# A change to a kernel

A Trainium2 kernel in raw Bass. Each change is traced through the code before it is run; then its result is given, and at the end why.

## The kernel

This version passes the check below. Parts that the changes do not touch are left out, as marked.

~~~python
from contextlib import ExitStack
import concourse.bass as bass
from concourse import mybir
ALU = mybir.AluOpType
ACT = mybir.ActivationFunctionType
F32 = mybir.dt.float32
F16 = mybir.dt.float16
I32 = mybir.dt.int32
AX_X = mybir.AxisListType.X
P = 128
B = 4
S = 256
T = 2
C = 512
CD = 96
KT = C // P
# ... lines 17 to 19 left out
FF = 4
# ... lines 21 to 26 left out
SEL0 = 64
SEL1 = 96
VW = DH1 + 1
# ... lines 30 to 35 stand in the diff
        "ident": 3.46, "down0": 0.76, "q1_ln": 5.19, "q1_xn": 5.34, "q1_xT": 1.66, "q1": 9.34, "k1": 2.61,
        "bounce": 9.52, "sT": 0.08, "oT": (4.08, 0.82), "aT": (3.6, 0.93), "y0": (3.23, 1.35), "v0": (4.7, 1.22),
        "k0": (-3.25, 0.76), "q0_ln": -6.62, "q0_xn": -1.88, "q0_xT": -0.3, "q0": (0.99, 0.95), "v1": 0.3,
        "zeros": -0.77, "wipe": -3.06, "init": (1.9, 2.63), "stack": 2.57, "rows": 3.42},
# ... lines 40 to 48 left out
SHIFTED = {
# ... lines 50 to 117 left out
    (7, 'send'): 24.75, (7, 'shares'): 16.74, (7, 'slope'): 9.45, (7, 'split'): (-0.51, 1.6), (7, 'stack'): 4.54,
    (7, 'stage'): (1.81, 1.72), (7, 'up0'): (-2.99, 0.88), (7, 'v1'): 0.87, (7, 'y0'): (-2.38, 1.92),
    (7, 'y1'): 9.74}
REST = [(0.12, 'oT1', 3, 0), (0.72, 'oT1', 3, 1), (1.17, 'aT1', 3), (1.4, 'h1', 3), (1.55, 'y1', 3),
# ... lines 122 to 129 stand in the diff
        heads = H0 if it < B else H1
        if place >= heads:
            it, place = it + 1, place - heads
        placed.append((it, place, len(placed), step))
# ... lines 134 to 145 left out
    for it in range(2 * B):
# ... lines 147 to 149 left out
        def step(name, *what, n=0):
            place = SHIFTED.get((it, name), at[name])
# ... lines 152 to 220 left out
        if it == 2 * B - 2:
# ... lines 222 to 226 left out
            for q in range(GROUPS):
                step("gT", "gT", 0, q, n=q)
    order = [what for _, _, _, what in sorted(placed)]
    placed = []
    for k in range(2 * SLOTS):
# ... lines 232 to 238 stand in the diff
                ("xT", "q1", b), ("q1", b), ("y1", b), ("ln", "ex", b), ("xn", "ex", b), ("xT", "ex", b), ("logits", b)]
        at = [order.index(what) for what in turn]
        assert at == sorted(at), turn
    return order
# ... lines 243 to 248 left out
def tokens(put, b, n):
# ... lines 250 to 253 left out
def build(nc, t, out):
    ctx = ExitStack()
    with ctx:
        def sb(name, shape, dt=F32):
            return ctx.enter_context(nc.sbuf_tensor(name, shape, dt))
        def sem(name):
            return ctx.enter_context(nc.semaphore(name))
        def sems(name, n):
            return [sem(f"{name}{i}") for i in range(n)]
        ident = sb("ident", [P, P])
        x_sb = sb("x_sb", [P, B * T, P])
        cT = sb("cT", [CD, 2, B * C], F16)
# ... lines 266 to 291 left out
        qS = sb("qS", [P, 2, H1, S], F16)
        kx = sb("kx", [P, 2, M0, C], F16)
        qx = sb("qx", [P, 2, M0, S], F16)
        v0 = sb("v0", [P, 2, KT, H0 * DH0])
        VR = VW * H1 + 32 - VW
        v1 = v0[:, 0, :, :].rearrange("p k n -> p (k n)")[:, 0:2 * KT * VR].rearrange("p (b k n) -> p b k n", b=2, k=KT)
        stage = v0[:, 1, 0:2, :]
        probs = sb("probs", [P, 8, KT * S])
        raw = probs[:, 0:2, :].rearrange("p a b -> p (a b)")[:, 0:B * KT * CD].rearrange("p (c d) -> p c d", d=CD)
        wc_in = probs[0:CD, 2:4, :].rearrange("p a b -> p (a b)")[:, 0:2 * H0 * DH0 + 2 * P]
        xn = sb("xn", [P, 2, T, P])
        xT = sb("xT", [P, 2, S])
        late = kS[:, 0, :, :].rearrange("p h n -> p (h n)").bitcast(F32)
        room = kx[:, :, :, :].rearrange("p s m n -> p (s m n)").bitcast(F32)
        at = [0]
        def part(n, dt=F32):
            n = -(-n * (2 if dt is F16 else 4) // 4)
            at[0] += n
            v = room[:, at[0] - n:at[0]]
            return v if dt is F32 else v.bitcast(dt)
        xe = qx[:, :, :, :].rearrange("p s m n -> p (s m n)").bitcast(F32).rearrange("p (t n) -> p t n", n=P)
# ... lines 313 to 327 left out
        lg = part(9 * NT * E).rearrange("p (i t e) -> p i t e", i=9, t=NT)
        mask = part(NT * E, F16).rearrange("p (t e) -> p t e", e=E)
        tiles_of = part(4 * E).rearrange("p (i e) -> p i e", e=E)
        turn = part(SLOTS)
# ... lines 332 to 344 stand in the diff
        fixed = [v.rearrange("p (i n) -> p i n", n=FF * S) for v in (
            kS[:, 1, :, :].rearrange("p h n -> p (h n)").bitcast(F32), region[:, 16384:24576].bitcast(F32))]
        warm_in = qx[:, 0, 0:2, :].rearrange("p m n -> p (m n)")
        psums = sb("psums", [P, 4, S])
        mrow = sb("mrow", [4, S], F16)
        sg = probs[:, 0, :].rearrange("p (a b) -> p a b", a=2)
        hp = probs[:, 1, :].rearrange("p (a b) -> p a b", a=2)
# ... lines 352 to 365 stand in the diff
        ld_wk0, ld_w0, ld_wc, ld_w1, ld_w2 = (sem(f"ld_{n}") for n in ("wk0", "w0", "wc", "w1", "w2"))
        wc_hi, wc_split, c_hi = sem("wc_hi"), sem("wc_split"), sem("c_hi")
        ld_stage = sems("ld_stage", 2)
        stage_free = sem("stage_free")
        stack_copied = sem("stack_copied")
        warm_set = sem("warm_set")
        const_pe, zero_kb, stack_init = sem("const_pe"), sem("zero_kb"), sem("stack_init")
        misc_full = sems("misc_full", 4)
        misc_free = sems("misc_free", 4)
        ln_var, ln_rstd, ln_xn = sem("ln_var"), sem("ln_rstd"), sem("ln_xn")
        k_hi, q_hi = sem("k_hi"), sem("q_hi")
        kA_landed, qA_landed = sems("kA_landed", 2), sems("qA_landed", 2)
        kB_landed, qB_landed = sem("kB_landed"), sem("qB_landed")
        kS_landed, qS_landed = sems("kS_landed", 2), sems("qS_landed", 2)
        k_bounced, q_bounced = sem("k_bounced"), sem("q_bounced")
        rows_set = sem("rows_set")
        sc_full, sc_free = sems("sc_full", 2), sems("sc_free", 2)
        sums_set = sem("sums_set")
        av_done, o_free = sem("av_done"), sem("o_free")
        f0b1_set, breaks, nodes, hidden = sem("f0b1_set"), sem("breaks"), sem("nodes"), sem("hidden")
        gate_dif, gate_exp, ex_kept = sem("gate_dif"), sem("gate_exp"), sem("ex_kept")
        mask_set, slots_set, experts_set = sem("mask_set"), sem("slots_set"), sem("experts_set")
        zeroed, sent, taken_hi = sem("zeroed"), sem("sent"), sem("taken_hi")
        ld_taken = sems("ld_taken", GROUPS)
        gu_full, sg_done, hp_done, hT_full, hh_done, hl_done = (sem(n) for n in ("gu_full", "sg_done", "hp_done", "hT_full", "hh_done", "hl_done"))
# ... lines 391 to 396 stand in the diff
        order = schedule()
        norms = [tuple(at) for kind, *at in order if kind == "ln"]
        misc = {}
        ring = {"short": False, 0: 0, 1: 0, 2: 0, 3: 0}
        def misc_take(pe, key):
            bank = len(misc) % 4 if not ring["short"] else 2 + len(misc) % 2
            ring[bank] += 1
            use = ring[bank]
            if use > 1:
                pe.wait_ge(misc_free[bank], use - 1)
            misc[key] = (bank, use)
            return p_misc[:, bank, :], misc_full[bank]
        def misc_wait(eng, key):
            bank, use = misc[key]
            eng.wait_ge(misc_full[bank], use)
            return p_misc[:, bank, :], misc_free[bank]
        def misc_done(eng, key):
# ... lines 414 to 419 stand in the diff
            return b * 2 + g if layer == 0 else B * 2 + b * 4 + g
        @block.tensor
        def _(pe):
            def transposes(key, parts):
                ps, full = misc_take(pe, key)
                at = 0
                for src in parts:
                    k, m = src.shape
                    last = pe.transpose(ps[0:m, at:at + k], src, ident[0:k, 0:k])
                    at += k
                last.then_inc(full, 1)
            def context(b):
# ... lines 432 to 436 left out
            def warm(n):
# ... lines 438 to 440 left out
            def keys0(b, m):
# ... lines 442 to 445 left out
                ps, full = misc_take(pe, ("k0", b, m))
                for i, (ws, cs) in enumerate(((0, 0), (1, 0), (0, 1))):
                    last = pe.matmul(ps, wc[:, ws, m * P:(m + 1) * P], cT[:, cs, b * C:(b + 1) * C], start=(i == 0), stop=(i == 2))
                last.then_inc(full, 1)
            def values0(b, kt):
                if b == 0 and kt == 0:
                    pe.wait_ge(wc_split, 2)
                ps, full = misc_take(pe, ("v0", b, kt))
                for i, (cs, ws) in enumerate(((0, 0), (0, 1), (1, 0))):
                    last = pe.matmul(ps, cT[:, cs, b * C + kt * P:b * C + (kt + 1) * P], wc[:, ws, H0 * DH0:2 * H0 * DH0],
                                     start=(i == 0), stop=(i == 2))
                last.then_inc(full, 1)
# ... lines 458 to 464 stand in the diff
                    pe.wait_ge(ld_w0, 16)
                misc_done(pe, ("xT", "q0", b))
                ps, full = misc_take(pe, ("q0", b, i))
# ... lines 468 to 470 left out
                last.then_inc(full, 1)
            def maxima(layer, b, h):
# ... lines 473 to 483 left out
                for i in range(T):
                    ps, full = misc_take(pe, ("max", layer, b, h, i))
                    pe.matmul(ps, q[:, i * P:(i + 1) * P], k, start=True, stop=True).then_inc(full, 1)
            def rows(layer, b, g):
# ... lines 488 to 491 left out
            def scores(layer, b, h):
# ... lines 493 to 552 left out
            def project0(b, i):
# ... lines 554 to 556 left out
                ps, full = misc_take(pe, ("y0", b, i))
# ... lines 558 to 560 left out
            def up0(b, i):
                n = norms.index(("f", b))
                misc_done(pe, ("xT", "f", b))
                ps, full = misc_take(pe, ("h0", b, i))
# ... lines 565 to 568 left out
            def down0(b):
                pe.wait_ge(hidden, b + 1)
                ps, full = misc_take(pe, ("z0", b))
# ... lines 572 to 576 left out
                last.then_inc(full, 1)
            def keys1(b):
                if b == 0:
                    pe.wait_ge(ld_w2, 16 * 9)
                ps, full = misc_take(pe, ("k1", b))
# ... lines 582 to 584 left out
                last.then_inc(full, 1)
            def values1(b):
                ps, full = misc_take(pe, ("v1", b))
# ... lines 588 to 592 left out
                last.then_inc(full, 1)
            def queries1(b):
                n = norms.index(("q1", b))
                misc_done(pe, ("xT", "q1", b))
                ps, full = misc_take(pe, ("q1", b))
                pe.matmul(ps[:, 0:S], wq1[:, :], xT[:, n % 2, :], start=True, stop=True).then_inc(full, 1)
# ... lines 599 to 606 left out
            def up1(b):
                misc_done(pe, ("aT1", b))
                ps, full = misc_take(pe, ("h1", b))
                for f in range(2):
                    last = pe.matmul(ps[:, f * S:(f + 1) * S], f1w1[:, f * P:(f + 1) * P], aT[:, 0:S], start=True, stop=True)
                last.then_inc(full, 1)
            def down1(b):
                misc_done(pe, ("h1", b))
                ps, full = misc_take(pe, ("y1", b))
# ... lines 616 to 619 left out
                last.then_inc(full, 1)
            def logits(b):
                n = norms.index(("ex", b))
                misc_done(pe, ("xT", "ex", b))
                ps, full = misc_take(pe, ("logits", b))
                for i in range(T):
                    last = pe.matmul(ps[:, i * E:(i + 1) * E], xT[:, n % 2, i * P:(i + 1) * P], wg[:, :], start=True, stop=True)
                last.then_inc(full, 1)
            def count(half):
                pe.wait_ge(mask_set, half + 1)
                if half == 0:
                    pe.wait_ge(consts_set, 1)
                ps, full = misc_take(pe, ("count", half))
                pe.matmul(ps[:, 0:NT * E], before[:, :], mask[:, :, :].rearrange("p i e -> p (i e)"), start=True, stop=False)
                for i in range(NT - 1):
                    n = NT - 1 - i
                    pe.matmul(ps[:, (i + 1) * E:NT * E], all_ones[:, :], mask[:, i, :].unsqueeze(1).broadcast_to([P, n, E]),
                              start=False, stop=(i == NT - 2))
                for i in range(NT):
                    last = pe.matmul(ps[:, NT * E:NT * E + E], all_ones[:, :], mask[:, i, :], start=(i == 0), stop=(i == NT - 1))
# ... lines 640 to 646 stand in the diff
                    pe.wait_ge(experts_set, half + 1)
                misc_done(pe, ("gT", half, j // 4))
                chosen[k] = pe.value_load(expert_id[0:1, half, j:j + 1], min_val=0, max_val=E - 1)
# ... lines 650 to 663 left out
            def hidden_t(k):
# ... lines 665 to 672 left out
            def down(k):
                pe.wait_ge(hl_done, k + 1)
                ps, full = misc_take(pe, ("ym", k))
                for f in range(FF):
                    w = ew2[:, bass.ds(chosen[k], 1), f, :, :].rearrange("p e s n -> p (e s n)")
                    pe.matmul(ps[:, 0:2 * P], hh[:, k % 2, 0, f * P:(f + 1) * P], w, start=(f == 0), stop=False)
                for f in range(FF):
                    w = ew2[:, bass.ds(chosen[k], 1), f, 0, :].rearrange("p e n -> p (e n)")
# ... lines 681 to 687 stand in the diff
            for kind, *at in order:
                if kind in steps:
                    steps[kind](*at)
        @block.vector
        def _(dve):
            chain = [0]
            def link(ins):
                chain[0] += 1
                ins.then_inc(dve_chain, 1)
                dve.wait_ge(dve_chain, chain[0])
            def norm(kind, b):
# ... lines 699 to 708 left out
            def normed(kind, b):
                n = norms.index((kind, b))
                dve.wait_ge(ln_rstd, n + 1)
                if n >= 2:
                    misc_done(dve, ("xT", *norms[n - 2]))
# ... lines 714 to 720 stand in the diff
            def split_w(n):
                cols = slice(0, H0 * DH0) if n == 0 else slice(H0 * DH0, None)
                dve.wait_ge(wc_hi, n + 1)
                dve.tensor_tensor(wc[:, 1, cols], wc_in[:, cols], wc[:, 0, cols], ALU.subtract).then_inc(wc_split, 1)
            def context(b):
                dve.wait_ge(c_hi, b + 1)
                ps, free = misc_wait(dve, ("cT", b))
                cols = slice(b * C, (b + 1) * C)
                dve.tensor_tensor(cT[:, 1, cols], ps[0:CD, :], cT[:, 0, cols], ALU.subtract).then_inc(free, 1)
            def keys0(b, m):
                dve.wait_ge(k_hi, b * M0 + m + 1)
                ps, free = misc_wait(dve, ("k0", b, m))
                dve.tensor_tensor(kx[:, 1, m, :], ps, kx[:, 0, m, :], ALU.subtract).then_inc(free, 1)
            def queries0(b, i):
                dve.wait_ge(q_hi, b * 2 + i + 1)
                ps, free = misc_wait(dve, ("q0", b, i))
                dve.tensor_tensor(qx[:, 1, 2 * i:2 * i + 2, :].rearrange("p m n -> p (m n)"), ps,
                                  qx[:, 0, 2 * i:2 * i + 2, :].rearrange("p m n -> p (m n)"), ALU.subtract).then_inc(free, 1)
            def maxima(layer, b, h):
                for i in range(T):
                    ps, free = misc_wait(dve, ("max", layer, b, h, i))
                    dve.tensor_reduce(mx[:, b % 2, i, h:h + 1], ps, AX_X, ALU.max).then_inc(free, 1)
            def init(n):
# ... lines 744 to 747 left out
            def rows(layer, b, g):
                heads = slice(4 * g, 4 * g + 4)
                dst = qB[SEL0:SEL0 + 4, b % 2, heads, :] if layer == 0 else qS[SEL1:SEL1 + 4, b % 2, heads, :]
                misc_done(dve, ("rows", layer, b, g))
                dve.tensor_copy(dst, mrow[:, :].unsqueeze(1).broadcast_to([4, 4, S])).then_inc(rows_set, 1)
                dve.wait_ge(rows_set, group_number(layer, b, g) + 1)
            def sums_t(b):
                ps, free = misc_wait(dve, ("sT", b))
                dve.reciprocal(rden[:, :, 0:H0], ps.rearrange("p (i h r) -> p i h r", i=T, r=32)[:, :, :, 0]).then_inc(free, 1)
                misc_done(dve, ("sT", b))
            def heads_t(b, i):
                ps, free = misc_wait(dve, ("oT", b, i))
                dve.tensor_tensor(a0[:, :].rearrange("p (h d) -> p h d", h=H0), ps.rearrange("p (h d) -> p h d", h=H0),
                                  rden[:, i, 0:H0].unsqueeze(2).broadcast_to([P, H0, DH0]), ALU.mult).then_inc(free, 1)
            def add_to_x(b, key, bias, tiles=slice(0, T)):
                ps, free = misc_wait(dve, key)
                n = tiles.stop - tiles.start
                tokens, biased = x_sb[:, b * T:(b + 1) * T, :][:, tiles, :], ytmp[:, tiles, :]
                dve.tensor_tensor(biased, ps[:, 0:n * P].rearrange("p (a b) -> p a b", a=n),
                                  bias.unsqueeze(1).broadcast_to([P, n, P]), ALU.add).then_inc(free, 1)
                misc_done(dve, key)
                link(dve.tensor_tensor(tokens, tokens, biased, ALU.add))
            def project0(b, i):
                if b == 0 and i == 0:
                    dve.wait_ge(ld_w1, 16 * 6)
                    dve.tensor_scalar(f0b1x[:, :], f0b1[:, :], FIX, None, ALU.mult).then_inc(f0b1_set, 1)
# ... lines 774 to 779 left out
            def floor(b):
                N, F, G, Y1 = (fixed[b // 2][:, i, :] for i in range(4))
                link(dve.tensor_scalar(G, N, -(STEP - 1) / 2, BREAK, ALU.add, ALU.add))
                dve.scalar_tensor_tensor(F, G, BREAK, N, ALU.subtract, ALU.subtract).then_inc(breaks, 1)
# ... lines 784 to 796 left out
            def add0(b):
                ps, free = misc_wait(dve, ("z0", b))
# ... lines 799 to 805 left out
            def keys1(b):
                dve.wait_ge(k_hi, B * M0 + b + 1)
                ps, free = misc_wait(dve, ("k1", b))
                dve.scalar_tensor_tensor(kx[:, 1, 0, :], ps, bk1[:, 0:1], kx[:, 0, 0, :], ALU.add, ALU.subtract).then_inc(free, 1)
            def values1(b):
                ps, free = misc_wait(dve, ("v1", b))
# ... lines 812 to 818 left out
            def queries1(b):
                dve.wait_ge(q_hi, 2 * B + b + 1)
                ps, free = misc_wait(dve, ("q1", b))
                dve.scalar_tensor_tensor(qx[:, 1, 0, :], ps[:, 0:S], bq1[:, 0:1], qx[:, 0, 0, :], ALU.add, ALU.subtract).then_inc(free, 1)
            def heads_t1(b, i):
                ps, free = misc_wait(dve, ("oT1", b, i))
                cols = ps.rearrange("p (h r) -> p h r", r=32)
                link(dve.reciprocal(rden[:, i, :], cols[:, :, DH1]))
                dve.tensor_tensor(a0[:, i * P:(i + 1) * P].rearrange("p (h d) -> p h d", h=H1), cols[:, :, 0:DH1],
                                  rden[:, i, :].unsqueeze(2).broadcast_to([P, H1, DH1]), ALU.mult).then_inc(free, 1)
            def add1(b):
                add_to_x(b, ("y1", b), f1b2[:, :])
            def logits(b):
                ps, free = misc_wait(dve, ("logits", b))
# ... lines 833 to 835 left out
                dve.tensor_copy(lg[:, 0, b * T:(b + 1) * T, :], ps[:, 0:T * E].rearrange("p (t e) -> p t e", t=T)).then_inc(free, 1)
            def route(half):
# ... lines 838 to 840 left out
                def wide(v):
                    return v.unsqueeze(2).broadcast_to([P, NT, E])
                link(dve.tensor_reduce(top, logit, AX_X, ALU.max))
                dve.tensor_tensor(dif, logit, wide(top), ALU.subtract).then_inc(gate_dif, 1)
            def shares(half):
                ex, prob = (lg[:, i, :, :] for i in (2, 3))
# ... lines 847 to 866 left out
            def best(half):
# ... lines 868 to 874 left out
            def place(half):
                tiles, first, end, part = (tiles_of[:, i, :] for i in range(4))
                pos, slotted, this, other = (lg[:, i, :, :] for i in (6, 7, 8, 1))
                high, both = slot[:, 1, :], slot[:, 2, :]
                def wide(v):
                    return v.unsqueeze(2).broadcast_to([P, NT, E])
                if half == 0:
                    dve.wait_ge(consts_set, 1)
                ps, free = misc_wait(dve, ("count", half))
# ... lines 884 to 887 left out
                dve.scalar_tensor_tensor(pos, first.unsqueeze(1).broadcast_to([P, NT, E]), float(P),
                                         ps[:, 0:NT * E].rearrange("p (i e) -> p i e", i=NT), ALU.mult, ALU.add).then_inc(free, 1)
                misc_done(dve, ("count", half))
                link(dve.scalar_tensor_tensor(slotted, pos, 1.0, mask[:, :, :], ALU.add, ALU.mult))
# ... lines 892 to 897 stand in the diff
                                       end.unsqueeze(1).broadcast_to([P, SLOTS, E]), ALU.is_ge))
                link(dve.tensor_reduce(expert[:, :], past[:, :, :], AX_X, ALU.add))
                dve.tensor_scalar(expert_id[:, half, :], expert[:, :], E - 1.0, None, ALU.min).then_inc(experts_set, 1)
                link(dve.tensor_tensor(this, slotted, wide(high), ALU.is_equal))
                link(dve.tensor_tensor(this, this, comb[:, :, :], ALU.mult))
                link(dve.tensor_tensor(other, comb[:, :, :], this, ALU.subtract))
                dve.tensor_reduce(share[:, half, 0, :], other, AX_X, ALU.add)
                link(dve.tensor_reduce(share[:, half, 1, :], this, AX_X, ALU.add))
            def taken_t(half, q):
                dve.wait_ge(taken_hi, half * GROUPS + q + 1)
# ... lines 908 to 913 stand in the diff
                    dve.wait_ge(hT_full, k - 1)
                dve.tensor_tensor(hp[:, k % 2, :], sg[:, k % 2, :], p_sc[:, k % 2, :], ALU.mult).then_inc(hp_done, 1)
            def low(k):
                dve.wait_ge(hh_done, k + 1)
# ... lines 918 to 937 stand in the diff
        @block.scalar
        def _(act):
            def copy_out(dst, key, src=lambda ps: ps):
                ps, free = misc_wait(act, key)
                act.copy(dst, src(ps)).then_inc(free, 1)
# ... lines 943 to 952 left out
            def context(b):
                ps, _free = misc_wait(act, ("cT", b))
                act.copy(cT[:, 0, b * C:(b + 1) * C], ps[0:CD, :]).then_inc(c_hi, 1)
            def keys0(b, m):
                if b and m == 0:
                    stacked(act, b)
                ps, _free = misc_wait(act, ("k0", b, m))
                act.copy(kx[:, 0, m, :], ps).then_inc(k_hi, 1)
            def values0(b, kt):
                copy_out(v0[:, b % 2, kt, :], ("v0", b, kt))
            def xt(kind, b):
                n = norms.index((kind, b))
                copy_out(xT[:, n % 2, :], ("xT", kind, b), lambda ps: ps[:, 0:S])
            def queries0(b, i):
                if b and i == 0:
                    stacked(act, b)
                ps, _free = misc_wait(act, ("q0", b, i))
                act.copy(qx[:, 0, 2 * i:2 * i + 2, :].rearrange("p m n -> p (m n)"), ps).then_inc(q_hi, 1)
            def rows(layer, b, g):
# ... lines 972 to 998 left out
            def up0(b, i):
                if b == 0 and i == 0:
                    act.wait_ge(f0b1_set, 1)
                ps, free = misc_wait(act, ("h0", b, i))
# ... lines 1003 to 1028 left out
            def up1(b):
                ps, free = misc_wait(act, ("h1", b))
# ... lines 1031 to 1035 left out
            def taken_t(half, q):
# ... lines 1037 to 1048 left out
            def high(k):
                act.wait_ge(hT_full, k + 1)
                if k >= 2:
                    misc_wait(act, ("ym", k - 2))
                act.copy(hh[:, k % 2, 0, :], p_o[:, k % 2, :]).then_inc(hh_done, 1)
            def result(k):
                ps, _free = misc_wait(act, ("ym", k))
# ... lines 1056 to 1058 left out
            steps = {"split_w": split_w, "cT": context, "k0": keys0, "v0": values0, "xT": xt, "q0": queries0, "rows": rows, "sc": softmax, "av": outputs,
# ... lines 1060 to 1065 left out
        def _(pool):
            chain = [0]
            def link(ins):
                chain[0] += 1
                ins.then_inc(pool_chain, 1)
                pool.wait_ge(pool_chain, chain[0])
            def norm(kind, b):
# ... lines 1073 to 1080 left out
            def init(n):
# ... lines 1082 to 1100 left out
            def sums(b, h):
# ... lines 1102 to 1107 left out
                tiles = [probs[:, h % 8, kt * S:(kt + 1) * S] for kt in range(KT)]
                link(pool.tensor_tensor(psums[:, h % 4, :], tiles[0], tiles[1], ALU.add))
                link(pool.tensor_tensor(psums[:, h % 4, :], psums[:, h % 4, :], tiles[2], ALU.add))
                pool.tensor_tensor(psums[:, h % 4, :], psums[:, h % 4, :], tiles[3], ALU.add).then_inc(sums_set, 1)
                pool.wait_ge(sums_set, u + 1)
            def send(half):
# ... lines 1114 to 1135 stand in the diff
                link(pool.memset(before[:, :], 1.0))
                pool.affine_select(out=before[:, :], in_=before[:, :], compare_op=ALU.is_gt, fill=0.0, base=0,
                                   pattern=[[1, P]], channel_multiplier=-1)
                for j in range(SLOTS):
                    last = pool.memset(turn[:, j:j + 1], float(j))
                last.then_inc(consts_set, 1)
            def split(c):
                w, e = (c % 2, c // 2) if c < 2 * E else (2, c - 2 * E)
                pool.wait_ge(ld_stage[c % 2], 16 * (c // 2 + 1))
                if w < 2:
                    high, low, whole = ew[w][:, e, 0, :], ew[w][:, e, 1, :], stage[:, c % 2, :]
                else:
                    high, low, whole = ew2[:, e, :, 0, :], ew2[:, e, :, 1, :], stage[:, c % 2, :].rearrange("p (f n) -> p f n", f=FF)
                link(pool.tensor_copy(high, whole))
                pool.tensor_tensor(low, whole, high, ALU.subtract).then_inc(stage_free, 1)
# ... lines 1151 to 1154 left out
            pool.sem_inc(const_pe, 1)
            link(pool.memset(mhalf[:, :], -0.5))
            link(pool.memset(node_bias[:, 0:1], -BREAK / FIX))
# ... lines 1158 to 1164 stand in the diff
        @block.sync
        def _(sp):
            def row(v):
# ... lines 1168 to 1180 left out
            def stack0(b):
                def part(dst, src, i, low, landed):
                    sp.dma_start(dst[:, b % 2, i::2, :], src[64 * i:64 * i + 64, low, :, :]).then_inc(landed, 16)
# ... lines 1184 to 1198 left out
            def bounce(b):
# ... lines 1200 to 1204 left out
            def stack1(b):
# ... lines 1206 to 1209 left out
                for i in range(2):
                    heads = slice(8 * i, 8 * i + 8)
                    for scr, dst, landed in ((dk, kS, kS_landed), (dq, qS, qS_landed)):
                        if dst is qS and i == 0:
                            sp.wait_ge(q_bounced, 32 * (b + 1))
                            if b == 1:
                                sp.wait_ge(zeroed, 32)
                        view = scr[b].rearrange("s (d h) n -> (s d) h n", h=H1)
                        sp.dma_start(dst[0:3 * DH1, b % 2, heads, :], view[:, heads, :]).then_inc(landed[i], 16)
            def zeros():
# ... lines 1220 to 1223 left out
            def stage_in(c):
# ... lines 1225 to 1231 left out
                dst = stage[:, c % 2, :]
                if w == 2:
                    dst = dst.rearrange("p (f d) -> p f d", f=FF)
                sp.dma_start(dst, experts[w][e]).then_inc(ld_stage[c % 2], 16)
            def fetch(half):
                sp.wait_ge(sent, 16 * 2 * NT * (half + 1))
                if half == 0:
                    sp.wait_ge(sc_full[1], head_number(1, B - 1, 0))
                for q in range(GROUPS):
# ... lines 1241 to 1258 stand in the diff
                sp.dma_start(wo0[:, :, :], t["L0_xattn_Wo"].rearrange("(m p) n -> p m n", p=P)).then_inc(ld_w1, 16)
                sp.dma_start(f0w1[:, :], t["L0_ffn_w1"]).then_inc(ld_w1, 16)
                sp.dma_start(f0w2[:, :, :], t["L0_ffn_w2"].rearrange("(m p) n -> p m n", p=P)).then_inc(ld_w1, 16)
# ... lines 1262 to 1264 left out
                for dst, src in ((wq1, "L1_xattn_Wq"), (f1w1, "L1_xattn_W1"),
                                 (wg, "L1_ffn_Wg"), (f1b1, "L1_xattn_b1"), (bq1, "L1_xattn_bq"), (bk1, "L1_xattn_bk")):
                    sp.dma_start(dst[:, :], t[src]).then_inc(ld_w2, 16)
# ... lines 1268 to 1274 stand in the diff
            sp.wait_ge(stored, 16 * B * T)
_INS = ['x', 'ctx_768', 'L0_xattn_Wq', 'L0_xattn_Wk', 'L0_xattn_Wv', 'L0_xattn_Wo', 'L0_xattn_bo', 'L0_ffn_w1', 'L0_ffn_b1',
        'L0_ffn_w2', 'L0_ffn_b2', 'L1_xattn_Wq', 'L1_xattn_bq', 'L1_xattn_Wk', 'L1_xattn_bk', 'L1_xattn_Wv', 'L1_xattn_bv',
        'L1_xattn_W1', 'L1_xattn_b1', 'L1_xattn_W2', 'L1_xattn_b2', 'L1_ffn_Wg', 'L1_ffn_W1', 'L1_ffn_W2', 'L1_ffn_W3']
def kernel(**inputs):
# ... lines 1280 to 1285 left out
    for name in _INS:
# ... lines 1287 to 1289 left out
        if name in ("L1_xattn_Wq", "L1_xattn_bq", "L1_xattn_Wk", "L1_xattn_bk"):
            axis = 0 if a.shape[1] == 1 else 1
# ... lines 1292 to 1299 left out
~~~

## The check

Each version is built for the chip and then run in the instruction-level simulator with its race detector on. The run must end, and the outputs must be finite and agree with the reference within bounds. A version can fail by a data race, a semaphore race, a deadlock, NaN or inf, wrong values, a read of memory that it has not written, or a refusal by the build. The simulator fills memory that was never written with NaN and refuses most reads of bytes that still belong to an earlier tile.

## Change 1, to the kernel above

~~~diff
--- before.py
+++ after.py
@@ -30,6 +30,7 @@
 NT = B * T // 2
 SLOTS = 2 * NT + E - 1
 GROUPS = -(-SLOTS // 4)
+WIDE = P + 2
 PLACES = {
     0: {"max": (1.86, 0.79), "sum": -0.41, "av": (3.3, 0.77), "f_ln": -2.84, "f_xn": -2.17, "f_xT": 4.05,
         "up0": (1.6, 0.1), "round": 7.85, "floor": 1.73, "nodes": -2.0, "slope": 6.04, "interp": 1.03,
@@ -122,8 +123,8 @@
         (1.93, 'ln', 'ex', 3), (2.05, 'xn', 'ex', 3), (3.06, 'xT', 'ex', 3), (3.27, 'logits', 3),
         (3.29, 'route', 1), (3.51, 'shares', 1), (3.63, 'compare', 1), (3.68, 'rank', 1), (4.61, 'best', 1),
         (4.79, 'count', 1), (4.84, 'place', 1), (5.44, 'send', 1), (8.85, 'fetch', 1), (13.62, 'gT', 1, 0),
-        (13.86, 'gT', 1, 1), (17.72, 'gT', 1, 2), (18.76, 'gT', 1, 3), (19.42, 'pick', 0), (20.61, 'mix', 0, 0),
-        (21.99, 'mix', 0, 1), (26.65, 'mix', 0, 2), (31.47, 'mix', 0, 3)]
+        (13.86, 'gT', 1, 1), (17.72, 'gT', 1, 2), (18.76, 'gT', 1, 3), (17.5, 'pick', 0), (19.7, 'pick', 1), (21.7, 'pick', 2),
+        (23.7, 'pick', 3), (20.9, 'mix', 0, 0), (22.9, 'mix', 0, 1), (24.9, 'mix', 0, 2), (26.9, 'mix', 0, 3), (0.3, 'numbers'), (19.55, 'dest')]
 def schedule():
     placed = []
     def put(it, place, *step):
@@ -232,7 +233,7 @@
         placed += [(k, ("gu", k)), (k + 1.3, ("hT", k)), (k + 2.6, ("dn", k))]
     placed += [(at, tuple(what)) for at, *what in REST]
     order += [what for at, what in sorted(placed, key=lambda step: step[0])]
-    order += [("pick", 1)] + [("mix", 1, i) for i in range(NT)]
+    order += [("back",)] + [("mix", 1, i) for i in range(NT)]
     for b in range(B):
         turn = [("y0", b, 1), ("ln", "f", b), ("xn", "f", b), ("xT", "f", b), ("up0", b, 0), ("up0", b, 1), ("round", b), ("floor", b),
                 ("nodes", b), ("slope", b), ("interp", b), ("ident", b), ("down0", b), ("ln", "q1", b), ("xn", "q1", b),
@@ -332,13 +333,18 @@
         past = part(SLOTS * E).rearrange("p (t e) -> p t e", e=E)
         expert = part(SLOTS)
         slot = part(3 * NT).rearrange("p (i t) -> p i t", i=3)
-        taken, takenT0 = late[:, 0:SLOTS * P], late[:, SLOTS * P:2 * SLOTS * P].bitcast(F16)
-        taken = taken.rearrange("p (t n) -> p t n", n=P)
+        taken, takenT0 = late[:, 0:SLOTS * WIDE], late[:, SLOTS * WIDE:SLOTS * (WIDE + P)].bitcast(F16)
+        taken = taken.rearrange("p (t n) -> p t n", n=WIDE)
         before = part(P, F16)
         all_ones = part(P, F16)
         expert_id = part(2 * SLOTS).bitcast(I32).rearrange("p (i t) -> p i t", i=2)
         slot_id = part(4 * NT).bitcast(I32).rearrange("p (h s t) -> p h s t", h=2, s=2)
         share = part(4 * NT).rearrange("p (h s t) -> p h s t", h=2, s=2)
+        rows1 = part(NT * WIDE).rearrange("p (t n) -> p t n", n=WIDE)
+        slot_number, own_row, is_first = part(SLOTS), part(SLOTS), part(SLOTS)
+        dest = part(SLOTS).bitcast(I32)
+        def expert_rows(i):
+            return xe[:, i, :] if i < NT else rows1[:, i - NT, 0:P]
         gs = sb("gs", [P, 4, NT])
         tri = sb("tri", [P, E, E])
         comb = sb("comb", [P, NT, E])
@@ -352,14 +358,16 @@
         hh = probs[:, 2, :].bitcast(F16).rearrange("p (b s n) -> p b s n", b=2, s=2)
         y_low = probs[:, 3, 0:2 * P].rearrange("p (b n) -> p b n", b=2)
         y_sb = probs[:, 3, 2 * P:6 * P].rearrange("p (b n) -> p b n", b=4)
-        picks = [probs[:, i, :].rearrange("p (s i n) -> p s i n", s=2, i=NT) for i in (4, 7)]
+        picks = [probs[:, 4, :].rearrange("p (s i n) -> p s i n", s=2, i=NT),
+                 probs[:, 7, :].rearrange("p (i s n) -> p s i n", s=2, i=NT)]
         takenT = [v.rearrange("p (s n) -> p s n", s=2)
                   for v in (takenT0, probs[:, 5:7, :].rearrange("p i n -> p (i n)")[:, 0:SLOTS * P].bitcast(F16))]
         p_sc = ctx.enter_context(nc.psum_tensor("p_sc", [P, 2, 512], F32))
         p_o = ctx.enter_context(nc.psum_tensor("p_o", [P, 2, 512], F32))
         p_misc = ctx.enter_context(nc.psum_tensor("p_misc", [P, 4, 512], F32))
-        d_in = [nc.dram_tensor(f"slots_in{i}", (SLOTS * P, P), F32).ap() for i in range(2)]
-        d_out = [nc.dram_tensor(f"slots_out{i}", (SLOTS * P, P), F32).ap() for i in range(2)]
+        d_in = [nc.dram_tensor(f"slots_in{i}", (SLOTS * P, (P, WIDE)[i]), F32).ap() for i in range(2)]
+        d_out = nc.dram_tensor("slots_out", (SLOTS * P, P), F32).ap()
+        d_rows = nc.dram_tensor("token_rows", (3 + 2 * NT * P + SLOTS * P, P), F32).ap()
         dk = nc.dram_tensor("k_scratch", (B, 3, P, C), F16).ap()
         dq = nc.dram_tensor("q_scratch", (B, 3, P, S), F16).ap()
         ld_x, ld_c = sems("ld_x", 2), sems("ld_c", 2)
@@ -391,6 +399,8 @@
         y_half, y_set = sem("y_half"), sem("y_set")
         y_kept, picked = sems("y_kept", 4), sems("picked", NT)
         consts_set = sem("consts_set")
+        dest_set, y_back = sem("dest_set"), sems("y_back", NT)
+        y_sent = sems("y_sent", 4)
         mixed = sem("mixed")
         dve_chain, pool_chain = sem("dve_chain"), sem("pool_chain")
         stored = sem("stored")
@@ -414,6 +424,8 @@
             bank, use = misc[key]
             eng.wait_ge(misc_free[bank], use)
         block = ctx.enter_context(nc.Block())
+        def sent_of(k):
+            return (k - SLOTS) // 4 + 1
         def head_number(layer, b, h):
             return b * H0 + h if layer == 0 else B * H0 + b * H1 + h
         def group_number(layer, b, g):
@@ -458,7 +470,7 @@
             def xt(kind, b):
                 n = norms.index((kind, b))
                 pe.wait_ge(ln_xn, n + 1)
-                transposes(("xT", kind, b), [xn[:, n % 2, i, :] if kind != "ex" else xe[:, b * T + i, :] for i in range(T)])
+                transposes(("xT", kind, b), [xn[:, n % 2, i, :] if kind != "ex" else expert_rows(b * T + i) for i in range(T)])
             def queries0(b, i):
                 n = norms.index(("q0", b))
                 if b == 0 and i == 0:
@@ -640,7 +652,11 @@
                 last.then_inc(full, 1)
             def taken_t(half, q):
                 pe.wait_ge(ld_taken[q], 16 * (half + 1))
-                transposes(("gT", half, q), [taken[:, t, :] for t in range(4 * q, min(4 * q + 4, SLOTS))])
+                transposes(("gT", half, q), [taken[:, t, 0:P] for t in range(4 * q, min(4 * q + 4, SLOTS))])
+            def numbers():
+                pe.wait_ge(consts_set, 1)
+                ps, full = misc_take(pe, ("numbers",))
+                pe.matmul(ps[:, 0:SLOTS], before[:, :], all_ones[:, 0:SLOTS], start=True, stop=True).then_inc(full, 1)
             def gate_up(k):
                 half, j = k // SLOTS, k % SLOTS
                 if j == 0:
@@ -681,7 +697,7 @@
                     last = pe.matmul(ps[:, 0:P], hh[:, k % 2, 1, f * P:(f + 1) * P], w, start=False, stop=(f == FF - 1))
                 last.then_inc(full, 1)
             chosen = {}
-            steps = {"count": count, "gT": taken_t, "hT": hidden_t, "warm": warm, "cT": context, "k0": keys0, "v0": values0, "xT": xt, "q0": queries0, "max": maxima, "rows": rows, "sc": scores,
+            steps = {"count": count, "numbers": numbers, "gT": taken_t, "hT": hidden_t, "warm": warm, "cT": context, "k0": keys0, "v0": values0, "xT": xt, "q0": queries0, "max": maxima, "rows": rows, "sc": scores,
                      "av": attend, "sT": sums_t, "oT": heads_t, "aT": heads_back, "y0": project0, "up0": up0, "down0": down0,
                      "k1": keys1, "v1": values1, "q1": queries1, "oT1": heads_t1, "aT1": heads_back1, "h1": up1, "y1": down1,
                      "logits": logits, "gu": gate_up, "dn": down}
@@ -714,7 +730,7 @@
                 if kind == "ex" and b == 0:
                     dve.wait_ge(q_bounced, 32 * B)
                 for i in range(T):
-                    dst = xn[:, n % 2, i, :] if kind != "ex" else xe[:, b * T + i, :]
+                    dst = xn[:, n % 2, i, :] if kind != "ex" else expert_rows(b * T + i)
                     last = dve.tensor_scalar(dst, x_sb[:, b * T + i, :], meanvar[:, n % 2, i, 0:1],
                                              rstd[:, n % 2, i:i + 1], ALU.subtract, ALU.mult)
                 last.then_inc(ln_xn, 1)
@@ -892,6 +908,8 @@
                 dve.tensor_reduce(high, slotted, AX_X, ALU.max)
                 link(dve.tensor_reduce(both, slotted, AX_X, ALU.add))
                 link(dve.tensor_tensor(slot[:, 0, :], both, high, ALU.subtract))
+                if half == 1:
+                    dve.tensor_scalar(rows1[:, :, P + 1], slot[:, 0, :], 1.0, None, ALU.subtract)
                 dve.tensor_scalar(slot_id[:, half, :, :], slot[:, 0:2, :], 1.0, None, ALU.subtract).then_inc(slots_set, 1)
                 link(dve.tensor_tensor(end, first, tiles, ALU.add))
                 link(dve.tensor_tensor(past[:, :, :], turn[:, :].unsqueeze(2).broadcast_to([P, SLOTS, E]),
@@ -908,6 +926,21 @@
                 ps, free = misc_wait(dve, ("gT", half, q))
                 at = slice(4 * q * P, min(4 * q + 4, SLOTS) * P)
                 dve.tensor_tensor(takenT[half][:, 1, at], ps[:, 0:at.stop - at.start], takenT[half][:, 0, at], ALU.subtract).then_inc(free, 1)
+            def numbers():
+                dve.wait_ge(consts_set, 1)
+                ps, free = misc_wait(dve, ("numbers",))
+                link(dve.scalar_tensor_tensor(rows1[:, :, P], turn[:, 0:NT], float(P), ps[:, 0:NT], ALU.mult, ALU.add))
+                dve.tensor_scalar(rows1[:, :, P], rows1[:, :, P], 2.0, 2.0, ALU.mult, ALU.add)
+                dve.scalar_tensor_tensor(slot_number[:, :], turn[:, :], float(P), ps[:, 0:SLOTS], ALU.mult, ALU.add).then_inc(free, 1)
+                misc_done(dve, ("numbers",))
+                link(dve.tensor_scalar(own_row[:, :], slot_number[:, :], 2.0 * NT * P + 2, None, ALU.add))
+            def destinations():
+                for q in range(GROUPS):
+                    dve.wait_ge(ld_taken[q], 16 * 2)
+                link(dve.tensor_tensor(is_first[:, :], taken[:, :, P + 1], slot_number[:, :], ALU.is_equal))
+                link(dve.scalar_tensor_tensor(own_row[:, :], taken[:, :, P], 0.0, own_row[:, :], ALU.is_equal, ALU.mult))
+                link(dve.tensor_tensor(own_row[:, :], own_row[:, :], is_first[:, :], ALU.add))
+                dve.tensor_tensor(dest[:, :], taken[:, :, P], own_row[:, :], ALU.add).then_inc(dest_set, 1)
             def product(k):
                 dve.wait_ge(sg_done, k + 1)
                 if k >= 2:
@@ -918,20 +951,29 @@
                 dve.tensor_tensor(hh[:, k % 2, 1, :], p_o[:, k % 2, :], hh[:, k % 2, 0, :], ALU.subtract).then_inc(hl_done, 1)
             def result(k):
                 dve.wait_ge(y_half, k + 1)
-                if k >= 4:
+                if 4 <= k < SLOTS + 4:
                     dve.wait_ge(y_kept[k % 4], 16 * (k // 4))
+                elif k >= 4:
+                    dve.wait_ge(y_sent[k % 4], 16 * sent_of(k - 4))
                 ps, free = misc_wait(dve, ("ym", k))
                 dve.tensor_tensor(y_sb[:, k % 4, :], ps[:, 0:P], y_low[:, k % 2, :], ALU.add).then_inc(free, 1)
             def mix(half, i):
-                dve.wait_ge(picked[i], 16 * 2 * (half + 1))
+                if half == 0:
+                    dve.wait_ge(picked[i], 16 * 2)
+                else:
+                    dve.wait_ge(y_back[i], 16)
                 tokens = x_sb[:, half * NT + i, :]
-                link(dve.scalar_tensor_tensor(tokens, picks[half][:, 0, i, :], share[:, half, 0, i:i + 1], tokens, ALU.mult, ALU.add))
-                dve.scalar_tensor_tensor(tokens, picks[half][:, 1, i, :], share[:, half, 1, i:i + 1], tokens, ALU.mult, ALU.add).then_inc(mixed, 1)
+                for s in range(2):
+                    rows = picks[half][:, s if half == 0 else 1 - s, i, :]
+                    last = dve.scalar_tensor_tensor(tokens, rows, share[:, half, s, i:i + 1], tokens, ALU.mult, ALU.add)
+                    if s == 0:
+                        link(last)
+                last.then_inc(mixed, 1)
             dve.memset(warm_in.bitcast(F32), 0.0).then_inc(warm_set, 1)
             steps = {"split_w": split_w, "cT": context, "ln": norm, "xn": normed, "k0": keys0, "q0": queries0, "init": init, "max": maxima, "rows": rows, "sT": sums_t, "oT": heads_t,
                      "y0": project0, "round": rounded, "floor": floor, "slope": slope, "interp": interp, "ident": identity, "down0": add0,
                      "k1": keys1, "v1": values1, "q1": queries1, "oT1": heads_t1, "y1": add1, "logits": logits, "route": route, "shares": shares, "compare": compare, "rank": rank,
-                     "best": best, "place": place, "gT": taken_t, "gu": product, "hT": low, "dn": result, "mix": mix}
+                     "best": best, "place": place, "numbers": numbers, "dest": destinations, "gT": taken_t, "gu": product, "hT": low, "dn": result, "mix": mix}
             for kind, *at in order:
                 if kind in steps:
                     steps[kind](*at)
@@ -1114,22 +1156,29 @@
                 pool.wait_ge(slots_set, half + 1)
                 if half == 0:
                     pool.wait_ge(zeroed, 32)
+                rows = xe[:, 0:NT, :] if half == 0 else rows1
                 for i in range(NT):
                     if half or i:
                         pool.wait_ge(sent, 16 * 2 * (half * NT + i))
                     for s in range(2):
                         pool.indirect_dma_start(d_in[half], bass.IndirectOffsetOnAxis(ap=slot_id[:, half, s, i:i + 1], axis=0),
-                                                xe[:, half * NT + i, :], None).then_inc(sent, 16)
-            def pick(half):
-                last = SLOTS * (half + 1)
+                                                rows[:, i, :], None).then_inc(sent, 16)
+            def pick(i):
                 for s in range(4):
-                    pool.wait_ge(y_kept[s], 16 * ((last + 3 - s) // 4))
-                for i in range(NT):
-                    if half == 0 and i:
-                        pool.wait_ge(picked[i - 1], 16 * 2)
-                    for s in range(2):
-                        pool.indirect_dma_start(picks[half][:, s, i, :], None, d_out[half],
-                                                bass.IndirectOffsetOnAxis(ap=slot_id[:, half, s, i:i + 1], axis=0)).then_inc(picked[i], 16)
+                    pool.wait_ge(y_kept[s], 16 * ((SLOTS + 3 - s) // 4))
+                if i:
+                    pool.wait_ge(picked[i - 1], 16 * 2)
+                for s in range(2):
+                    pool.indirect_dma_start(picks[0][:, s, i, :], None, d_out,
+                                            bass.IndirectOffsetOnAxis(ap=slot_id[:, 0, s, i:i + 1], axis=0)).then_inc(picked[i], 16)
+            def to_tokens(k):
+                if k < SLOTS:
+                    return
+                misc_done(pool, ("ym", k))
+                if k == SLOTS:
+                    pool.wait_ge(dest_set, 1)
+                pool.indirect_dma_start(d_rows, bass.IndirectOffsetOnAxis(ap=dest[:, k - SLOTS:k - SLOTS + 1], axis=0),
+                                        y_sb[:, k % 4, :], None).then_inc(y_sent[k % 4], 16)
             def consts():
                 pool.wait_ge(k_bounced, 32 * B)
                 pool.memset(all_ones[:, :], 1.0)
@@ -1158,7 +1207,7 @@
             link(pool.memset(node_bias[:, 1:2], (STEP - BREAK) / FIX))
             link(pool.memset(ones[:, :], 1.0))
             pool.sem_inc(const_pe, 1)
-            steps = {"ln": norm, "sum": sums, "init": init, "send": send, "consts": consts, "pick": pick, "split": split}
+            steps = {"ln": norm, "sum": sums, "init": init, "send": send, "consts": consts, "pick": pick, "dn": to_tokens, "split": split}
             for kind, *at in order:
                 if kind in steps:
                     steps[kind](*at)
@@ -1241,18 +1290,27 @@
                     if half == 1:
                         misc_done(sp, ("gT", 0, q))
                     tiles = slice(4 * q, min(4 * q + 4, SLOTS))
-                    sp.dma_start(taken[:, tiles, :], d_in[half].rearrange("(t p) n -> p t n", p=P)[:, tiles, :]).then_inc(ld_taken[q], 16)
+                    sp.dma_start(taken[:, tiles, 0:(P, WIDE)[half]],
+                                 d_in[half].rearrange("(t p) n -> p t n", p=P)[:, tiles, :]).then_inc(ld_taken[q], 16)
             def keep(k):
+                if k >= SLOTS:
+                    return
                 misc_done(sp, ("ym", k))
-                sp.dma_start(d_out[k // SLOTS].rearrange("(t p) n -> p t n", p=P)[:, k % SLOTS, :], y_sb[:, k % 4, :]).then_inc(y_kept[k % 4], 16)
+                sp.dma_start(d_out.rearrange("(t p) n -> p t n", p=P)[:, k, :], y_sb[:, k % 4, :]).then_inc(y_kept[k % 4], 16)
+            def back():
+                for k in range(2 * SLOTS - 4, 2 * SLOTS):
+                    sp.wait_ge(y_sent[k % 4], 16 * sent_of(k))
+                for i in range(NT):
+                    sp.dma_start(picks[1][:, :, i, :], d_rows[2 + 2 * P * i:2 + 2 * P * (i + 1), :].rearrange("(p s) n -> p s n", s=2)).then_inc(y_back[i], 16)
             def store(half, i):
                 sp.wait_ge(mixed, half * NT + i + 1)
                 sp.dma_start(out.rearrange("b (i p) d -> p (b i) d", p=P)[:, half * NT + i, :], x_sb[:, half * NT + i, :]).then_inc(stored, 16)
             def wipe():
                 sp.wait_ge(stack_init, 4)
-                for half in range(2):
-                    sp.dma_start(d_in[half].rearrange("(t p) n -> p t n", p=P),
-                                 qS[:, 1, 0:SLOTS, :].bitcast(F32)).then_inc(zeroed, 16)
+                none = qS[:, 1, :, :].rearrange("p h n -> p (h n)").bitcast(F32)
+                for rows, wide in ((d_in[0], P), (d_in[1], WIDE)):
+                    sp.dma_start(rows.rearrange("(t p) n -> p t n", p=P),
+                                 none[:, 0:SLOTS * wide].rearrange("p (t n) -> p t n", n=wide)).then_inc(zeroed, 16)
             def rest_of_weights(n):
                 if n != 1:
                     return
@@ -1268,7 +1326,7 @@
                 sp.dma_start(f1w2[:, :, :], t["L1_xattn_W2"].rearrange("(m p) n -> p m n", p=P)).then_inc(ld_w2, 16)
                 sp.dma_start(bv1[:, :], row(t["L1_xattn_bv"])).then_inc(ld_w2, 16)
                 sp.dma_start(f1b2[:, :], row(t["L1_xattn_b2"])).then_inc(ld_w2, 16)
-            steps = {"stack0": stack0, "zeros": zeros, "bounce": bounce, "stack1": stack1, "stage": stage_in, "init": rest_of_weights, "wipe": wipe, "fetch": fetch, "dn": keep, "mix": store}
+            steps = {"stack0": stack0, "zeros": zeros, "bounce": bounce, "stack1": stack1, "stage": stage_in, "init": rest_of_weights, "wipe": wipe, "fetch": fetch, "dn": keep, "back": back, "mix": store}
             for kind, *at in order:
                 if kind in steps:
                     steps[kind](*at)
~~~

### Trace

1. The diff, in order.
- `WIDE = P + 2` = 130.
- REST: `pick` becomes four steps (17.5, 19.7, 21.7, 23.7), `mix 0` moves to 20.9..26.9, and `numbers` (0.3) and `dest` (19.55) are new. The tail becomes `back` plus `mix 1`.
- `taken` is 130 wide and `takenT0` shifts. New parts in `room`: `rows1`, `slot_number`, `own_row`, `is_first`, `dest`.
- `picks[1]` takes layout (i s n), `d_in[1]` has 130 columns, `d_out` is single, `d_rows` is new.
- New semaphores: `dest_set`, `y_back[4]`, `y_sent[4]`.
- PE: `expert_rows`, and the `numbers` matmul in one misc bank.
- DVE: `rows1` writes, `numbers`, `destinations`, waits in `result` and `mix`.
- Pool: `send` source, `pick(i)`, `to_tokens`.
- SP: `fetch` width, `keep` only for k < SLOTS, `back`, `wipe`.

2. Sizes. NT = 4. E is not printed. Groups 0..3 and `qS[:, 1, 0:SLOTS, :]` bound SLOTS to 13..16; E = 8 gives 15, used below. `late` holds 16·512/2 = 4096 fp32 if H1 = 16 (stack1 uses heads up to 16). `taken` needs 1950 and `takenT0` ends at 15·258 = 3870, so both fit. `xe` spans B·T = 8 tiles of 128 fp32, giving M0 = 4 and `room` = 2048 fp32. Printed parts from `lg` on: 288+16+32+15+120+15+12+64+64+30+16+16 = 688. `rows1` adds 520 and the four small ones 60, giving 1268. Lines 313 to 327 are left out, with 780 spare for any part there.

3. Can `rows1` in kx be written too early? Layer-1 keys use `kx[:, 0, 0, :]` (fp32 0..255) and `kx[:, 1, 0, :]` (1024..1279); the new parts reach the second. `numbers` on DVE waits `consts_set`, set by Pool after `pool.wait_ge(k_bounced, 32 * B)`, which closes it. `normed("ex", 2)` writes `rows1[:, 0:2, 0:P]` behind only the printed `q_bounced` wait of ex 0. DVE's `logits(0)` writes `lg`, also in kx; its three preceding lines and the place of ex 2 are left out. No printed line proves this order, nor does one show a violation. This stays the riskiest access.

4. The number matmul. `before[p, m]` is 1 where m - p > 0, so `before.T @ all_ones` gives m in output partition m. All values are exact. `slot_number[p, t]` = 128t + p. `rows1[:, :, P]` becomes 2(128i + p) + 2, and the link stands between its two writes. The last PSUM read carries the `free` increment, and `misc_done` orders `slot_number` before `own_row`. Each DVE op reads only one tensor from PSUM. The bank comes through `misc_take`, so its earlier consumer has released it. Start=True clears the bits over the 2 KiB bank, as the Trainium skill says under PSUM, and the bank has no other open group.

5. Send, half 1. Are all 130 columns written? Columns 0..127 come from `xn`, 128 from `numbers` at 0.3, and 129 from `place(1)` at 4.84, before the `slots_set` increment on the same engine. Pool waits `slots_set` 2. `d_in[1]` rows are 130 wide, matching `rows1[:, i, :]`. Half 0 still sends 128 columns.

6. Wipe. The source now reaches fp32 1950 of 2048, that is 30 words into head 15 of `qS[:, 1]`. Is head 15 zero then? `stack_init` 4 is waited, but the init lines are left out. Later writers: `stack1(1)` waits `zeroed` 32 before its first qS copy, and heads 8..15 follow in SP's order. `rows` writes heads 12..15 in one instruction, which already overlapped the old source, so the new bytes bring in no new writer there.

7. Fetch and `destinations`. The half-1 fetch writes columns 0..129 and DVE waits `ld_taken[q]` at 32 for all four q. A used slot has column 128 ≥ 2, so `own_row` is multiplied to 0. Dest = 2·token + 2, plus 1 if its number equals the lower slot. Tokens use rows 2..1025. Empty slots go to 1026 + slot ≤ 2945; `d_rows` has 3+1024+1920 = 2947 rows. Could empty slot 0 collide with slot 1 through `is_first`? Packing starts at slot 0 and half 1 has tokens, so slot 0 is occupied. No repeated destination arises in a DMA, which the Trainium skill's DMA page requires.

8. y_sb ring. k = 15 waits `y_kept[3]` at 48 (k = 3, 7, 11). k = 16 waits `y_kept[0]` at 64 (0, 4, 8, 12), and k = 18 waits `y_kept[2]` at 64 (2, 6, 10, 14). k = 19 waits `y_sent[3]` at 16·sent_of(15) = 16. k = 23 waits 32, for 15 and 19. k = 29 waits `y_sent[1]` at 16·sent_of(25) = 48 (17, 21, 25). Each semaphore has one DMA in flight, since the next write of that y_sb slot waits for the last.

9. Deadlock? Pool reaches `to_tokens(15)` at 17.6 and waits `dest_set`, which DVE gives at 19.55. Between them DVE runs `result(16)` at 18.6 (needs SP's keep 12) and gT steps (need fetch 1 at 8.85). The first DVE need for `y_sent` is `result(19)` at 21.6. `mix(0, 0)` at 20.9 needs pick 0 at 17.5, ahead of the blocked step. `pick` waits y_kept 64, 64, 64, 48, all produced by keeps 0..14. `mix(0, 3)` at 26.9 follows pick 3 at 23.7. The cycle question closes.

10. Back. k = 26..29 wait sent_of 3, 4, 4, 4, matching (18, 22, 26), (15, 19, 23, 27), (16, 20, 24, 28), (17, 21, 25, 29). All 15 scatters have therefore landed before SP reads rows 2..1025. Every token has two slots, so every row read is written. `picks[1][:, :, i, :]` is [P, 2, 128], like the source. Source index 0 is the higher slot and index 1 the lower; `mix` reads `1 - s`, and `share[..., 0]` is the lower (`other`). That matches. The probs slot 7 destination was last read in attention, and Pool's sums precede its scatters, hence `y_back`.

11. Up to four scatters plus picks may be outstanding on the Pool queue, where the old code kept two. The Trainium skill warns of too many descriptors for the carveout and gives no count to compare with, so this remains a small risk.

12. Weighing. Counts, indices, layout swap and step order all agree. Two points rest on left-out lines: the kx release before `rows1` gets ex 2, and zeros in head 15 of qS. The riskiest new access is the ex-2 write to `rows1`; the printed closing line exists only for `numbers` (`consts_set` behind `k_bounced`), with DVE's earlier write of `lg` in the same buffer needing such an order already. The forecast is a pass.

Verdict before the run: it passes the check (chance of passing: 77 in 100).

### Result

The version passed the check. It also gave the right result on a Trainium2 chip.

## Why change 1 passed

A near version failed with a data race:

~~~text
RaceCondition: Single-core race (core 0)
WRITE(token_rows) without proper synchronization with prior op WRITE(token_rows) that updates y_sent3 to 16, but this WRITE only waited on y_sent3 >= 0. Both are SDMA packets (numbered per (queue, engine) ring, over the whole run, in the order their producers registered them): prior is packets on SWDGE queue 0 (qPoolDynamic) engines 14,15 (#18 on engine 0); current is packets on SWDGE queue 0 (qPoolDynamic) engines 8,9,10,11,12,13,14,15 (#20 on engine 0): the two DMAs spray these bytes over their engines differently (or the simulator does not know which engine moves which byte of one of them,  [cut]
[cut]
~~~

From that version to this one:

~~~diff
--- before.py
+++ after.py
@@ -342,5 +342,5 @@
         share = part(4 * NT).rearrange("p (h s t) -> p h s t", h=2, s=2)
         rows1 = part(NT * WIDE).rearrange("p (t n) -> p t n", n=WIDE)
-        slot_number, is_first = part(SLOTS), part(SLOTS)
+        slot_number, own_row, is_first = part(SLOTS), part(SLOTS), part(SLOTS)
         dest = part(SLOTS).bitcast(I32)
         def expert_rows(i):
@@ -368,5 +368,5 @@
         d_in = [nc.dram_tensor(f"slots_in{i}", (SLOTS * P, (P, WIDE)[i]), F32).ap() for i in range(2)]
         d_out = nc.dram_tensor("slots_out", (SLOTS * P, P), F32).ap()
-        d_rows = nc.dram_tensor("token_rows", (2 + 2 * NT * P, P), F32).ap()
+        d_rows = nc.dram_tensor("token_rows", (3 + 2 * NT * P + SLOTS * P, P), F32).ap()
         dk = nc.dram_tensor("k_scratch", (B, 3, P, C), F16).ap()
         dq = nc.dram_tensor("q_scratch", (B, 3, P, S), F16).ap()
@@ -934,9 +934,12 @@
                 dve.scalar_tensor_tensor(slot_number[:, :], turn[:, :], float(P), ps[:, 0:SLOTS], ALU.mult, ALU.add).then_inc(free, 1)
                 misc_done(dve, ("numbers",))
+                link(dve.tensor_scalar(own_row[:, :], slot_number[:, :], 2.0 * NT * P + 2, None, ALU.add))
             def destinations():
                 for q in range(GROUPS):
                     dve.wait_ge(ld_taken[q], 16 * 2)
                 link(dve.tensor_tensor(is_first[:, :], taken[:, :, P + 1], slot_number[:, :], ALU.is_equal))
-                dve.tensor_tensor(dest[:, :], taken[:, :, P], is_first[:, :], ALU.add).then_inc(dest_set, 1)
+                link(dve.scalar_tensor_tensor(own_row[:, :], taken[:, :, P], 0.0, own_row[:, :], ALU.is_equal, ALU.mult))
+                link(dve.tensor_tensor(own_row[:, :], own_row[:, :], is_first[:, :], ALU.add))
+                dve.tensor_tensor(dest[:, :], taken[:, :, P], own_row[:, :], ALU.add).then_inc(dest_set, 1)
             def product(k):
                 dve.wait_ge(sg_done, k + 1)
~~~

The easiest place to break is the destination of empty slots. Their wiped rows carry 0 in both extra columns, and up to four scatters into `token_rows` are in flight, because `to_tokens` has no wait between them beyond the `y_sb` ring. The near version computed `dest` as `taken[:, :, P]` plus `is_first`, which gives row 0 for every empty slot past slot 0. Its message names two WRITEs of `token_rows`. The prior one raises `y_sent3` to 16, so it is the scatter of k = 15. The current one waited only for `y_sent3 >= 0` and is likely k = 16, 17 or 18, since `result(19)` waits for 16.

The kept line is `taken[:, :, P], 0.0, own_row[:, :], ALU.is_equal, ALU.mult`. An empty slot keeps 1026 + its slot number. A used slot gets 0 there and lands in rows 2 to 1025. Slot 0 is occupied, so `is_first` moves no empty slot. All destinations differ, across scatters as well as within one, and the largest, 2945, fits in 2947 rows.

The rule, that unordered writes of the same bytes race, is from the message. The Trainium skill's "DMA: Bandwidth & Descriptors" adds that indices within one scatter must be unique. `back` never reads row 0, so harm from the near version on a chip is unlikely (not run).

The trace in hindsight. The forecast was right. Step 7 decided it: it gives tokens 2..1025 and empty slots 1026 + slot. It concludes only that no destination repeats "in a DMA"; the near failure lies between two scatters, which its row ranges also exclude but which it never asks.

Step 11 is false: "where the old code kept two". The old `pick` waited between its gathers only under `if half == 0 and i:`, so `pick(1)` issued 2·NT = 8 gathers with no wait between them. The new code has at most 4 scatters and 2 gathers, 6 in all.

Steps 3 and 6 rested on left-out lines, for the release of `kx` and the zeros in head 15 of `qS`. The passing run settles both for the checker, and the chip run gave right results.

To carry over. When several indirect scatters into one DRAM tensor are in flight, compute the destination of padding entries as well as real ones, and check that rows are distinct across all the scatters and inside the tensor. A shared dump row that nobody reads still fails the race check.
